# A change to a kernel

A Trainium2 kernel in Tile. Each change is traced through the code before it is run; then its result is given, and at the end why.

## The inputs

From the reference program:

~~~python
kernel_name = 'mk_perceiver_d1_seqx_r4_887c45'
~~~

The reference program's inputs, by name, type and shape:

~~~text
x: float32 [16, 64, 1024]
ctx_1024: float32 [16, 1601, 256]
mask_SxS2_ff0: float32 [64, 1601]
L0_attn_w_gate: float32 [2752, 1024]
L0_attn_w_up: float32 [2752, 1024]
L0_attn_w_down: float32 [1024, 2752]
L0_ffn_router_w: float32 [8, 1024]
L0_ffn_router_b: float32 [8]
L0_ffn_A: float32 [8, 16, 1024]
L0_ffn_Bm: float32 [8, 1024, 16]
~~~

## The kernel

This version passes the check below. Parts that the changes do not touch are left out, as marked.

~~~python
import math
from contextlib import ExitStack
import concourse.bass as bass
import concourse.tile as tile
from concourse import mybir
from concourse.masks import make_identity
from concourse._compat import with_exitstack
F32 = mybir.dt.float32
I32 = mybir.dt.int32
# ... lines 10 to 15 stand in the diff
PSUM = bass.MemoryType.PSUM
P = 128
B, S, D = 16, 64, 1024
T, C = 1601, 256
HD = 32
NT = B * S // P
NTC = (T + P - 1) // P
TL = T - (NTC - 1) * P
PARTS = [(0, 289), (289, 801), (801, 1089), (1089, T)]
NCH = len(PARTS)
I = 2752
IC = 344
NIC = I // IC
NH = D // P
NIB = (I + P - 1) // P
NCC = NIC // 2
NB = NIB // 2
PARTS_D = [(0, 3), (3, 6), (6, 9), (9, NB)]
HC = D // 2
WC = 3 * HC
GW, DW = NCC * (NH // 2) * IC, NB * HC
NU = 16
assert I % 2 == 0
K_ZERO = I // 2
E, R = 8, 16
SCALING = 8.0 / R
EPS = 1e-5
# ... lines 43 to 58 left out
):
    nc = tc.nc
    const = ctx.enter_context(tc.tile_pool(name="const", bufs=1))
    dram = ctx.enter_context(
        tc.tile_pool(name="dram", bufs=1, space=bass.MemoryType.DRAM)
    )
    small = ctx.enter_context(tc.tile_pool(name="small", bufs=4))
    ident = const.tile([P, P], F32, name="ident")
    make_identity(nc, ident)
    neg_half = const.tile([P, 1], F32, name="neg_half")
    nc.gpsimd.memset(neg_half, -0.5)
# ... lines 70 to 79 left out
    class Norm:
        def __init__(self, xt, name):
            self.xt, self.name = xt, name
            self.st = small.tile([P, 2, 6], F32, tag="st", name=f"st_{name}")
        def half(self, j):
            dve.bn_stats(self.st[:, j, :], self.xt[:, j * 512 : (j + 1) * 512])
        def end(self):
            name = self.name
            mv = small.tile([P, 2], F32, tag="mv", name=f"mv_{name}")
            dve.bn_aggr(mv, self.st)
            ve = small.tile([P, 1], F32, tag="ve", name=f"ve_{name}")
            dve.tensor_scalar(ve, mv[:, 1:2], EPS, None, ALU.add)
            rstd = small.tile([P, 1], F32, tag="rstd", name=f"rstd_{name}")
# ... lines 93 to 95 left out
    def new_pool(stack, name, bufs, side="left", space=bass.MemoryType.SB):
        return stack.enter_context(
            tc.tile_pool(name=name, bufs=bufs, side=side, space=space, reuse_waits="tile")
# ... lines 99 to 124 left out
    def sums_in(u):
        (w, _), n = sum_columns(u)
        sums[u] = twp.tile([P, 4, DW // NU], F32, tag="tw", name=f"tw{u}")[:, :, :n]
        pool.dma_start(sums[u], w)
    def sums_made(u):
        b11, b12, b21, b22 = (sums[u][:, j, :] for j in range(4))
        pool.tensor_tensor(b12, b12, b11, ALU.subtract)
        pool.tensor_tensor(b22, b22, b12, ALU.subtract)
        pool.tensor_tensor(b11, b22, b11, ALU.subtract)
        pool.tensor_tensor(b21, b21, b22, ALU.subtract)
    def sums_out(u):
        (_, t), _ = sum_columns(u)
        pool.dma_start(t, sums[u])
# ... lines 138 to 144 left out
    def load_kv(b):
# ... lines 146 to 148 left out
        for h in range(2):
            rows = ctx_t[b, h * P : (h + 1) * P]
# ... lines 151 to 167 left out
    def scaled_rows(i, norm, engine):
        xn = xnp.tile([P, 2, 4, 4, HD], F32, tag="xn", name=f"xn{i}")
# ... lines 170 to 186 left out
    class Group:
# ... lines 188 to 191 left out
        def scores(self, c, spare=False):
# ... lines 193 to 202 left out
            t0, t1 = PARTS[c]
# ... lines 204 to 210 left out
            for g in range(4):
                rows = slice(g * HD, (g + 1) * HD)
# ... lines 213 to 220 left out
        def masked(self, c, heads=range(4)):
            t0, t1 = PARTS[c]
            for g in heads:
                dve.tensor_tensor_reduce(
# ... lines 225 to 227 left out
                    scale=1.0,
# ... lines 229 to 231 left out
                    accum_out=self.mx[:, g, c : c + 1],
# ... lines 233 to 236 left out
        def softmax(self, g):
            act.activation(
                self.sc[g], self.sc[g], AF.Exp, bias=self.nm[:, g : g + 1], scale=1.0,
                accum_out=self.sums[:, g : g + 1],
            )
        def turn(self, heads):
            copies, rest = [], None
# ... lines 244 to 278 left out
        def keep(self):
# ... lines 280 to 293 left out
    def finish_tile(i, h, home=ps_t, tag="pt"):
        if h == 0:
            att[i] = xnp.tile([P, 2, 4, 4, HD], F32, tag="xn", name=f"att{i}")
        rows = att[i][:, h]
        pt = home.tile([P, 4, P], F32, tag=tag, name=f"pto{i}_{h}")
        for r in range(4):
            pe.transpose(
                pt[:, r, :], oT[i][:, h, r].rearrange("p b s -> p (b s)"), ident
            )
        def add():
            pool.tensor_tensor(
                rows, rows, rs_tok[i][:, h].unsqueeze(3).to_broadcast([P, 4, 4, HD]),
                ALU.mult,
            )
            xv = x[i].rearrange("p (h g r d) -> p h r g d", h=2, g=4, r=4)
            pool.tensor_tensor(xv[:, h], xv[:, h], rows, ALU.add)
        return (rows, pt.rearrange("p r (g d) -> p r g d", g=4)), add
# ... lines 311 to 314 left out
    norm = Norm(x[0], "q0")
    for j in range(2):
        norm.half(j)
    norm.end()
    xn = scaled_rows(0, norm, dve)
    warm = ps_t.tile([P, 4, P], F32, tag="pt", name="warm")
    for _ in range(24):
        pe.transpose(warm[:, 0, :], ident, ident)
    for h in range(2):
        turn_queries(0, xn, h)
    for group, c in [(groups[0], c) for c in range(NCH)] + [(groups[1], c) for c in range(2)]:
        group.scores(c, spare=c % 2 == 1)
        if c % 2 == 0:
            for _ in range(4):
                pe.transpose(group.ps[3][:, 3 * P :], ident, ident)
# ... lines 330 to 332 left out
    first, first_xn = (xnp, otp), {}
    for n in range(ng):
# ... lines 335 to 337 left out
        if m == 2 and i < NT:
# ... lines 339 to 341 left out
        if n == ng - 3:
            for j in range(2):
                x[j] = xp.tile([P, D], F32, tag="x", name=f"x{j}_f")
                sp_queue.dma_start(x[j], xs[j])
        for d in range(2):
            add = None
            long = (groups[n + 1], 2 * d + 1) if n + 1 < ng and n + d > 0 else None
            short = (groups[n + 1 + d], 2 - 2 * d) if n + 1 + d < ng else None
            if long:
                long[0].scores(long[1])
            if i < NT and d == 1 and m >= 6:
                turn_queries(i, xn, m - 6)
            if n > 8 and 3 <= 2 * m + d <= 4:
                copy, add = finish_tile(i - 2, 1 - d)
                act.copy(*copy)
            copies = group.turn((2 * d, 2 * d + 1))
            on_act = 3 if last else 5
            for copy in copies[:on_act]:
                act.copy(*copy)
            if long:
                long[0].masked(long[1], (3, 0, 1, 2))
            for copy in copies[on_act:]:
                dve.tensor_copy(*copy)
            if short:
                short[0].scores(short[1])
                short[0].masked(short[1])
            if d == 0:
                for g in (2, 3):
                    group.softmax(g)
            elif n + 1 < ng:
                for g in range(2):
                    groups[n + 1].softmax(g)
            if add:
                add()
            if n > 0:
# ... lines 377 to 387 stand in the diff
                if (m, d) in ((4, 0), (5, 0)):
                    norm.half(m - 4)
# ... lines 390 to 395 stand in the diff
                norm.half(0)
                norm.half(1)
                norm.end()
                dve.tensor_scalar(xn, x[d], norm.mean, norm.rstd, ALU.subtract, ALU.mult)
                first_xn[d] = xn
    early.close()
    ring = new_pool(ffn, "ring", 6)
    hsp = new_pool(ffn, "hS", 2)
    sp = {0: new_pool(ffn, "s0", 2)}
# ... lines 405 to 413 stand in the diff
        xdp = new_pool(ffn, "xd", 1)
        selp = new_pool(ffn, "sel", 1)
        mw = new_pool(ffn, "moe_w", 1)
        mp = new_pool(ffn, "moe", 1)
        rp = new_pool(ffn, "route", 2)
        marks = ps_o.tile([P, 512], F32, tag="po", name="marks").bitcast(I32)
        ra_sb = mw.tile([P, NH, E + E * R], F32, name="ra_sb")
        nc.scalar.dma_start(ra_sb, ra)
        bm_sb = mw.tile([E * R, D], F32, name="bm_sb")
# ... lines 423 to 431 stand in the diff
    A21 = S3
    PRODUCTS = {
        1: (A11, (0, 0)), 2: (A12, (0, 2)), 3: (S4, (0, 3)), 4: (A22, (1, 2)),
        5: (S1, (1, 1)), 6: (S2, (1, 3)), 7: (S3, (1, 0)),
    }
    ORDER = [6, 1, 2, 5, 7, 3, 4]
    def weight_part(k, quarter, c0, c1, name):
        w = ring.tile([P, WC], F32, tag="w", name=name)[:, : c1 - c0]
        summed, q = quarter
# ... lines 441 to 447 stand in the diff
            for j in range(4):
                pe.transpose(pt[:, j, :], src()[:, j * P : (j + 1) * P], ident)
# ... lines 450 to 479 stand in the diff
        for c in range(NCC):
            box = {}
            banks = {p: plan.hold("pg") for p in ORDER}
            held_u, opening = plan.hold("u"), plan.hold("opening")
            def unit(p, c=c, box=box):
                factor, quarter = PRODUCTS[p]
                w = weight_part(
                    k, quarter, c * 4 * IC, (c + 1) * 4 * IC, f"w_{name}_{c}_{p}"
                )
                pg = ps_g.tile([P, HC], F32, tag="pg", name=f"pg_{name}_{c}_{p}")
                box[p] = pg[:, :IC]
                for j in range(NH // 2):
                    pe.matmul(
                        box[p], hS[n][:, factor, j, :], w[:, j * IC : (j + 1) * IC],
                        start=(j == 0), stop=(j == NH // 2 - 1),
                    )
            def home(i, half, c=c):
                return s[i][:, (half * NCC + c) * IC : (half * NCC + c + 1) * IC]
            def summed(dst, q0, q1, box=box, c=c, home=home):
                if dst == "u":
                    box[dst] = tmu.tile([P, HC], F32, tag="u", name=f"u_{name}_{c}")[:, :IC]
                elif dst not in box and not gated:
                    box[dst] = home(*dst)
                elif dst not in box:
                    box[dst] = tmv.tile([P, IC], F32, tag="v", name=f"v_{name}_{c}_{dst}")
                if q1:
                    dve.tensor_tensor(box[dst], box[q0], box[q1], ALU.add)
                else:
                    act.copy(box[dst], box[q0])
            def end(dst, box=box, home=home):
                rows = home(*dst)
                if gated:
                    pool.tensor_tensor(rows, rows, box[dst], ALU.mult)
                else:
                    act.activation(rows, rows, AF.Silu)
            def sum_task(args, deps, frees=(), takes=None, engine="DVE", f=summed):
                return add(
                    engine, 0.44, lambda: f(*args), deps, 0, takes=takes, frees=frees
                )
            def ended(dst, dep, frees=None, c=c, f=end):
                i, half = dst
                done[i][half * NCC + c] = add(
                    "POOL" if gated else "ACT", 0.9 if gated else 0.44, lambda: f(dst),
                    [dep] + (gated or []), 0, frees=frees,
                )
            t = {}
            for j, p in enumerate(ORDER):
                t[p] = add(
                    "PE", 2.32, lambda p=p, f=unit: f(p),
                    first(p) + ([t[ORDER[j - 1]]] if j else []), rank,
                    takes=(banks[p], None if j else opening),
                    frees=(
                        opening if p == 7 else None,
# ... lines 533 to 535 left out
            c11, c12, c21, c22 = (i1, 0), (i1, 1), (i2, 0), (i2, 1)
            held = {q: plan.hold("v") if gated else None for q in (c11, c12, c21, c22)}
# ... lines 538 to 543 left out
                (c21, 7, "u"), [t["12"], t[7]], (banks[7], held_u), held[c21]
            )
            t["22"] = sum_task((c22, 5, c21), [t["21"]], banks[5], held[c22])
            ended(c22, t["22"], held[c22])
            ended(c12, sum_task((c12, 3, c12), [t["12"], t[3]], banks[3]), held[c12])
            ended(
                c21, sum_task((c21, 4, c21), [t["22"], t[4]], banks[4]), held[c21]
            )
        return done
# ... lines 553 to 559 stand in the diff
                if i == i1:
                    hS[n] = hsp.tile([P, 7, NH // 2, P], F32, tag="hS", name=f"hS{n}")
                pool.memset(s[i][:, I:], 0.0)
                if i not in first_xn:
                    nc.sync.dma_start(s[i][:, D : 2 * D], xs[i])
            if i == i1:
                held_h[n] = plan.hold("hS")
            t = add(
                "POOL", 0.1, start, after(i), rank,
                takes=held_h[n] if i == i1 else None,
            )
            if i == i2:
                t.deps.append(began)
# ... lines 573 to 580 stand in the diff
                    quad_turned(
# ... lines 582 to 588 stand in the diff
            return lambda: engine.tensor_tensor(
                *(hS[n][:, q].rearrange("p k t -> p (k t)") for q in (dst, q0, q1)), op
# ... lines 591 to 600 stand in the diff
        box = {}
        def magnitudes():
            for j, i in enumerate(pair):
                a[j] = selp.tile([P, I], F32, tag=f"a{j}", name=f"a{i}")
                rank = selp.tile([P, I], I16, tag=f"rank{j}", name=f"rank{n}_{j}")
                box[f"rank{j}"], box[f"keep{j}"] = rank, rank.bitcast(BF16)
                dve.tensor_scalar(
                    a[j].bitcast(I32), s[i][:, :I].bitcast(I32), 0x7FFFFFFF, None,
# ... lines 609 to 615 stand in the diff
            box["over"] = small.tile([P, 2], F32, tag="over", name=f"over{n}")
        t = add("DVE", 3.4, magnitudes, gated[pair[0]] + gated[pair[1]] + after, 1)
        upped = up([t])
        for bit in range(30, -1, -1):
            def below():
                dve.tensor_scalar(
                    box["junk0"], a[0], box["cand"][:, 0:1].bitcast(F32),
                    float(-K_ZERO), ALU.is_lt, ALU.add,
                    accum_out=box["over"][:, 0:1],
# ... lines 625 to 631 stand in the diff
                gone = marks[:, 2 * bit : 2 * bit + 2]
                dve.tensor_scalar(
                    gone, box["over"], 0.0, float(1 << bit), ALU.is_ge, ALU.mult
                )
                cand = small.tile([P, 2], I32, tag="cand", name=f"cand{n}_{bit}")
                dve.scalar_tensor_tensor(
                    cand, box["cand"], (1 << bit) >> 1, gone,
                    ALU.bitwise_or, ALU.bitwise_xor,
                )
                box["cand"] = cand
                box["over"] = small.tile([P, 2], F32, tag="over", name=f"over{n}_{bit}")
# ... lines 643 to 688 stand in the diff
                    rows, keep = (
                        q[:, :I].rearrange("p (h c) -> p h c", h=2)[
                            :, :, c * IC : (c + 1) * IC
                        ]
                        for q in (s[i], box[f"keep{j}"])
                    )
                    pool.tensor_tensor(rows, rows, keep, ALU.mult)
                deps = [t, upped[i][c], upped[i][NCC + c]]
                kept[i].append(add("POOL", 1.8, zero, deps, 0))
            marked[j] = kept[i]
            kept[i] = kept[i] * 2
        return kept, t
    def turned(pair, rank, upped):
        done = {i: [] for i in pair}
        for q in range(0, NIB, 4):
            n = min(4, NIB - q)
            chunks = range(q * P // IC, min(NIC - 1, ((q + n) * P - 1) // IC) + 1)
            for i in pair:
                box, px = {}, plan.hold("px")
                def turn(q=q, n=n, i=i, box=box):
                    pt = px_tile([P, 4, P], f"ptd_{i}_{q}")
                    for c in range(q, q + n):
                        pe.transpose(
                            pt[:, c - q, :], s[i][:, c * P : (c + 1) * P], ident
                        )
                    box["pt"] = pt
                def copy(q=q, n=n, i=i, box=box):
                    act.copy(
                        s[i][:, q * P : (q + n) * P],
                        box["pt"][:, :n, :].rearrange("p c t -> p (c t)"),
                    )
                t = add(
                    "PE", 0.12 * n + 0.1, turn, [upped[i][c] for c in chunks], rank, takes=px
                )
                done[i] += [add("ACT", 0.52, copy, [t], 0, frees=px)] * n
        return done
    def down(pair, n, rank, turns):
# ... lines 726 to 731 stand in the diff
            if quarter == S1:
                return box["S1"][:, b0 * P : b1 * P]
            i, half = {
                A11: (i1, 0), S2: (i1, 0), A12: (i1, 1), S4: (i1, 1), S3: (i2, 0),
                A22: (i2, 1),
            }[quarter]
            return s[i][:, (half * NB + b0) * P : (half * NB + b1) * P]
        def turned(i, half, j):
            b0, b1 = PARTS_D[j]
            return turns[i][half * NB + b0 : half * NB + b1]
        def summed(j, dst, q0, q1, op):
            if dst == S1 and "S1" not in box:
                box["S1"] = sump.tile([P, NB * P], F32, tag="S1", name=f"S1_{n}")
            pool.tensor_tensor(rows(dst, j), rows(q0, j), rows(q1, j), op)
        def unit(p, j):
            quarter, weight = PRODUCTS[p]
            b0, b1 = PARTS_D[j]
            if j == 0:
                box[p] = ps_g.tile([P, HC], F32, tag="pg", name=f"pd_{n}_{p}")
            if p == 1 and j == 0:
                for i in pair:
                    x[i] = xdp.tile([P, D], F32, tag=f"x{i % 2}", name=f"xd{i}")
                    nc.sync.dma_start(x[i], xs[i])
            w = weight_part(2, weight, b0 * HC, b1 * HC, f"w_d{n}_{p}_{j}")
            for b in range(b0, b1):
                pe.matmul(
                    box[p], rows(quarter, j)[:, (b - b0) * P : (b - b0 + 1) * P],
                    w[:, (b - b0) * HC : (b - b0 + 1) * HC],
                    start=(b == 0), stop=(b == NB - 1),
                )
        def task(engine, cost, f, args, deps, rank=0, **kw):
# ... lines 763 to 769 stand in the diff
            box["u"] = tmu.tile([P, HC], F32, tag="u", name=f"u_d{n}")
            act.copy(box["u"], box[1])
        def end_u():
            dve.tensor_tensor(box["u"], box[6], box["u"], ALU.add)
        def to_x(i, half, what, engine):
            xo = x[i][:, half * HC : (half + 1) * HC]
            engine.tensor_tensor(xo, box[what], xo, ALU.add)
        sums = {
            5: sum_tasks(
                S1, A21, A22, ALU.add, lambda j: turned(i2, 0, j) + turned(i2, 1, j)
            )
        }
        sums[7] = sum_tasks(
            S3, A11, A21, ALU.subtract, lambda j: [sums[5][j]] + turned(i1, 0, j)
        )
        t, parts = {}, []
        def product(p, ready):
            t[p] = []
            for j, (b0, b1) in enumerate(PARTS_D):
                deps = ready(j) + parts[-1:]
                t[p].append(
# ... lines 791 to 797 stand in the diff
        product(1, lambda j: turned(i1, 0, j))
        sums[6] = sum_tasks(
            S2, S1, A11, ALU.subtract, lambda j: [t[1][j], sums[5][j], sums[7][j]]
        )
        product(5, lambda j: [sums[5][j]])
        product(7, lambda j: [sums[7][j]])
        product(6, lambda j: [sums[6][j]])
        product(2, lambda j: turned(i1, 1, j))
        sums[3] = sum_tasks(
            S4, A12, S2, ALU.subtract, lambda j: [t[2][j], t[6][j], sums[6][j]]
        )
        product(3, lambda j: [sums[3][j]])
        product(4, lambda j: turned(i2, 1, j))
        rows_of = {11: (i1, 0), 12: (i1, 1), 21: (i2, 0), 22: (i2, 1)}
        ends = {}
        def added(q, what, frees=(), engine="DVE"):
            deps = ([ends[q]] if q in ends else []) + t[what][-1:]
            ends[q] = task(
                engine, 0.6 if engine == "DVE" else 1.25, to_x,
                (*rows_of[q], what, dve if engine == "DVE" else pool), deps, frees=frees,
            )
        added(11, 1)
        added(12, 5)
        added(22, 5, banks[5])
        added(22, 7)
        added(21, 7, banks[7])
        t["p1"] = task("ACT", 0.52, start_u, (), t[1] + [ends[11]], frees=banks[1], takes=held_u)
        t["u"] = [task("DVE", 0.6, end_u, (), t[6] + [t["p1"]], frees=banks[6])]
        for q in (12, 21, 22):
            added(q, "u", held_u if q == 22 else (), "POOL")
# ... lines 828 to 834 stand in the diff
            return rp.tile([P, width], F32, tag=name, name=f"{name}_{i}")
        def first_largest(v, nm, name):
            eq, n, one = row(f"eq{name}"), row(f"n{name}"), row(f"one{name}")
            dve.tensor_scalar(eq, v, nm, 0.0, ALU.add, ALU.is_equal)
            dve.tensor_tensor_scan(n, eq, eq, 0.0, ALU.add, ALU.max)
# ... lines 840 to 846 stand in the diff
                pe.matmul(
                    pl, h3T()[:, k, :], ra_sb[:, k, :],
                    start=(k == 0), stop=(k == NH - 1),
                )
# ... lines 851 to 857 stand in the diff
            p = row("p")
            act.activation(p, box["lg"], AF.Exp, bias=box["nm"], scale=1.0)
            box["p"] = p
        def choose():
            lg, nm = box["lg"], box["nm"]
            one1 = first_largest(lg, nm, "1")
            rest, m2, sel = row("rest"), row("m2", 1), row("sel")
            dve.scalar_tensor_tensor(rest, one1, LOWEST, lg, ALU.mult, ALU.add)
            dve.tensor_reduce(m2, rest, AX.X, ALU.max, negate=True)
            one2 = first_largest(rest, m2, "2")
            dve.tensor_tensor(sel, one1, one2, ALU.add)
            box["sel"] = sel
# ... lines 870 to 911 stand in the diff
        done = []
        for j in range(2):
            cols = slice(j * 512, (j + 1) * 512)
            py = plan.hold("px")
            def back(j=j, cols=cols):
                py = px_tile([P, 512], f"py{i}_{j}")
                pe.matmul(py, box["hwT"], bm_sb[:, cols], start=True, stop=True)
                box["py", j] = py
            def result(j=j, cols=cols):
                dve.scalar_tensor_tensor(
                    s[i][:, cols], box["py", j], box["norm"], x[i][:, cols],
                    ALU.mult, ALU.add,
                )
                nc.sync.dma_start(out[i * P : (i + 1) * P, cols], s[i][:, cols])
            tb = add("PE", 0.9, back, [t], 0, takes=py)
            done.append(add("DVE", 0.7, result, [tb], 0, frees=py))
        return done
    pairs = [(i, i + 1) for i in range(0, NT, 2)]
    order = ["g0", "u0", "g1", "d0", "u1", "g2", "g3", "d1", "u2", "d2", "u3", "d3"]
    rank = {name: 10 + 10 * j for j, name in enumerate(order)}
    gated = [gate(pairs[0], 0, rank["g0"], lambda i: [])]
    t = add("PE", 2.9, lambda: groups[-1].values(0, NTC), [], rank["g0"] - 5)
    t = add("ACT", 0.3, lambda: groups[-1].keep(), [t], 0)
    def end():
        for h in range(2):
            copy, add = finish_tile(NT - 1, h, ps_x, "px")
            act.copy(*copy)
            add()
        nc.sync.dma_start(xs[NT - 1], x[NT - 1])
# ... lines 941 to 946 stand in the diff
            pair, n, gated[n], chosen,
            lambda t: widen(1, n, pair, rank[f"u{n}"], f"u{n}", lambda p: t, t),
        )
        chosen = [t]
        turns = turned(pair, rank[f"d{n}"] - 1, kept)
        downed = down(pair, n, rank[f"d{n}"], turns)
        for i in pair:
            ends[i] = experts(i, downed[i])
        if n == 0:
            gated.append(
                gate(pairs[3], 3, rank["g3"], lambda i: ends[i - 6])
            )
    plan.run()
class Plan:
# ... lines 961 to 963 left out
    class Task:
        def __init__(self, engine, cost, emit, deps, rank, takes, margin):
            self.engine, self.cost, self.emit = engine, cost, emit
            self.deps, self.rank, self.takes, self.margin = list(deps), rank, takes, margin
            self.end = None
    def __init__(self, buffers):
        self.buffers, self.tasks = buffers, []
        self.hold = self.Hold
    def add(self, engine, cost, emit, deps, rank, takes=None, frees=None, margin=0.0):
        holds, frees = (
            [hold for hold in (h if isinstance(h, tuple) else (h,)) if hold]
            for h in (takes, frees)
        )
        task = self.Task(engine, cost, emit, deps, rank, holds, margin)
        for hold in frees:
            hold.freed_by = task
        self.tasks.append(task)
        return task
    def run(self):
        hop = 0.1
        waiting = {e: [] for e in ("PE", "DVE", "ACT", "POOL")}
        for n, task in enumerate(self.tasks):
            task.key = (task.rank, n)
            waiting[task.engine].append(task)
        for tasks in waiting.values():
            tasks.sort(key=lambda task: task.key)
# ... lines 990 to 992 left out
        def done(task, engine):
            hops = hop * (task.engine != engine)
            return task.end is not None and task.end + hops <= now + 1e-9
        def free_of(hold):
            held, count = taken[hold.kind], self.buffers[hold.kind]
            return len(held) < count or done(held[-count].freed_by, "")
        while left:
            started = False
            for engine, tasks in waiting.items():
                if free[engine] > now:
                    continue
                for task in tasks:
                    if not all(done(d, engine) for d in task.deps):
                        continue
                    if task.margin and any(d.end + task.margin > now for d in task.deps):
                        continue
                    if not all(free_of(hold) for hold in task.takes):
                        continue
                    for hold in task.takes:
                        taken[hold.kind].append(hold)
                    task.emit()
                    task.end = free[engine] = now + task.cost
                    tasks.remove(task)
# ... lines 1016 to 1032 left out
):
# ... lines 1034 to 1059 left out
    for name, a in laid_out.items():
# ... lines 1061 to 1063 left out
        args.append(nc.dram_tensor(f"in_{name}_dram", a.shape, dt, kind="ExternalInput").ap())
    args.append(nc.dram_tensor("out_0_dram", (B * S, D), F32, kind="ExternalOutput").ap())
# ... lines 1066 to 1069 left out
~~~

## The check

Each version is built for the chip and then run in the instruction-level simulator with its race detector on. The run must end, and the outputs must be finite and agree with the reference within bounds. A version can fail by a data race, a semaphore race, a deadlock, NaN or inf, wrong values, a read of memory that it has not written, or a refusal by the build. The simulator fills memory that was never written with NaN and refuses most reads of bytes that still belong to an earlier tile. Tile gives a tile its slot at its first write; tiles of one tag take their slots in the order in which the code first writes them, while other ready work may be reordered; a deadlock over slots is found when the kernel is built.

## Change 1, to the kernel above

~~~diff
--- before.py
+++ after.py
@@ -10,6 +10,7 @@
 BF16 = mybir.dt.bfloat16
 I16 = mybir.dt.int16
 U8 = mybir.dt.uint8
+I8 = mybir.dt.int8
 AF = mybir.ActivationFunctionType
 ALU = mybir.AluOpType
 AX = mybir.AxisListType
@@ -377,11 +378,6 @@
                 groups[n - 1].values(*((0, NTC // 2), (NTC // 2, NTC))[d])
                 if d == 1:
                     groups[n - 1].keep()
-            if d == 1 and 0 <= n - 3 < 3 * NU:
-                sums_made(n - 3)
-                sums_out(n - 3)
-            if d == 1 and 0 <= n - 2 < 3 * NU:
-                sums_in(n - 2)
             if i < NT:
                 if (m, d) == (4, 0):
                     norm = Norm(x[i], f"q{i}")
@@ -390,6 +386,11 @@
                 if (m, d) == (5, 1):
                     norm.end()
                     xn = scaled_rows(i, norm, pool)
+            if d == 1 and 0 <= n - 3 < 3 * NU:
+                sums_made(n - 3)
+                sums_out(n - 3)
+            if d == 1 and 0 <= n - 2 < 3 * NU:
+                sums_in(n - 2)
             if last:
                 xn = first[d].tile([P, D], F32, tag=("xn", "oT")[d], name=f"xn_f{d}")
                 norm = Norm(x[d], f"f{d}")
@@ -405,9 +406,9 @@
     ps_g = new_pool(ffn, "ps_g", 5, "left", PSUM)
     ps_x = new_pool(ffn, "ps_x", 2, "right", PSUM)
     tmu, tmv = new_pool(ffn, "tmu", 2), new_pool(ffn, "tmv", 3)
-    selp = mp = rp = sump = xdp = ra_sb = bm_sb = rb_sb = marks = None
+    selp = mp = rp = sump = xdp = ra_sb = bm_sb = rb_sb = ra_sums = marks = None
     def attention_over():
-        nonlocal selp, mp, rp, sump, xdp, ra_sb, bm_sb, rb_sb, marks
+        nonlocal selp, mp, rp, sump, xdp, ra_sb, bm_sb, rb_sb, ra_sums, marks
         late.close()
         sp[1] = new_pool(ffn, "s1", 4)
         sump = new_pool(ffn, "S1", 1)
@@ -423,9 +424,10 @@
         nc.scalar.dma_start(bm_sb, bm)
         rb_sb = mw.tile([P, E], F32, name="rb_sb")
         nc.scalar.dma_start(rb_sb, router_b.to_broadcast([P, E]))
+        ra_sums = mw.tile([P, E + E * R], F32, name="ra_sums")
     def px_tile(shape, name):
         return ps_x.tile(shape, F32, tag="px", name=name)
-    plan = Plan({"pg": 5, "px": 2, "u": 2, "v": 3, "hS": 2, "opening": 1})
+    plan = Plan({"pg": 5, "px": 2, "u": 2, "v": 3, "hS": 2, "opening": 1, "S1": 1})
     add = plan.add
     s, hS, held_h, hs, a, marked = {}, {}, {}, {}, {}, {0: [], 1: []}
     A11, A12, A22, S1, S2, S3, S4 = range(7)
@@ -441,7 +443,7 @@
         home = ts[k] if summed else (wg, wu, wd)[k]
         nc.sync.dma_start(w, home[q, :, c0:c1])
         return w
-    def quad_turned(src, dst, rank, name, after):
+    def quad_turned(src, dst, rank, name, after, takes=None):
         box, px = {}, plan.hold("px")
         def turn():
             pt = px_tile([P, 4, P], f"pt_{name}")
@@ -450,30 +452,51 @@
             box["pt"] = pt
         def copy():
             act.copy(dst(), box["pt"])
-        t = add("PE", 0.55, turn, after, rank, takes=px)
+        t = add("PE", 0.55, turn, after, rank, takes=(px, takes))
         return add("ACT", 0.55, copy, [t], 0, frees=px)
+    def measured(rows, junk, rank, name, after, margin=0.0, on_dve=False):
+        box = {}
+        def one(tag):
+            box[tag] = small.tile([P, 1], F32, tag=tag, name=f"{tag}_{name}")
+            return box[tag]
+        def stats(j):
+            if j == 0:
+                box["st"] = small.tile([P, 2, 6], F32, tag="st", name=f"st_{name}")
+            dve.bn_stats(box["st"][:, j, :], rows()[:, j * 512 : (j + 1) * 512])
+            if j == 1:
+                mv = small.tile([P, 2], F32, tag="mv", name=f"mv_{name}")
+                dve.bn_aggr(mv, box["st"])
+                dve.tensor_scalar(one("ve"), mv[:, 1:2], EPS, None, ALU.add)
+                dve.tensor_scalar(one("minus"), mv[:, 0:1], -1.0, None, ALU.mult)
+        def mean():
+            act.activation(
+                junk(), rows(), AF.Copy, scale=-1.0 / D, accum_out=one("minus")
+            )
+        def squares():
+            act.activation(
+                junk(), rows(), AF.Square, bias=box["minus"], scale=1.0,
+                accum_out=one("sq"),
+            )
+        def power():
+            if not on_dve:
+                pool.tensor_scalar(one("ve"), box["sq"], 1.0 / D, EPS, ALU.mult, ALU.add)
+            pool.tensor_tensor(one("rstd"), box["ve"], neg_half, ALU.pow)
+        if on_dve:
+            t = add("DVE", 0.7, lambda: stats(0), after[:1], rank, margin=margin)
+            t = add("DVE", 1.25, lambda: stats(1), after[1:] + [t], rank, margin=margin)
+            return box, add("POOL", 0.6, power, [t], rank)
+        t = add("ACT", 1.25, mean, after, rank, margin=margin)
+        t = add("ACT", 1.25, squares, [t], rank)
+        return box, add("POOL", 0.9, power, [t], rank)
     def normed(rows, xn, rank, name, after, margin=0.0):
-        box = {}
-        def stats():
-            st = small.tile([P, 2, 6], F32, tag="st", name=f"st_{name}")
-            for j in range(2):
-                dve.bn_stats(st[:, j, :], rows()[:, j * 512 : (j + 1) * 512])
-            mv = small.tile([P, 2], F32, tag="mv", name=f"mv_{name}")
-            dve.bn_aggr(mv, st)
-            ve = small.tile([P, 1], F32, tag="ve", name=f"ve_{name}")
-            dve.tensor_scalar(ve, mv[:, 1:2], EPS, None, ALU.add)
-            box.update(mv=mv, ve=ve)
-        def power():
-            rstd = small.tile([P, 1], F32, tag="rstd", name=f"rstd_{name}")
-            pool.tensor_tensor(rstd, box["ve"], neg_half, ALU.pow)
-            box["rstd"] = rstd
+        box, t = measured(rows, xn, rank, name, after, margin)
+        def shift():
+            box["shift"] = small.tile([P, 1], F32, tag="shift", name=f"shift_{name}")
+            pool.tensor_tensor(box["shift"], box["minus"], box["rstd"], ALU.mult)
         def scale():
-            dve.tensor_scalar(
-                xn(), rows(), box["mv"][:, 0:1], box["rstd"], ALU.subtract, ALU.mult
-            )
-        t = add("DVE", 1.75, stats, after, rank, margin=margin)
-        t = add("POOL", 0.6, power, [t], rank)
-        return add("DVE", 0.85, scale, [t], rank)
+            act.activation(xn(), rows(), AF.Identity, bias=box["shift"], scale=box["rstd"])
+        t = add("POOL", 0.3, shift, [t], rank)
+        return add("ACT", 1.1, scale, [t], rank)
     def widen(k, n, pair, rank, name, first, gated):
         i1, i2 = pair
         done = {i: [None] * NIC for i in pair}
@@ -553,7 +576,7 @@
     def gate(pair, n, rank, after):
         i1, i2 = pair
         engine, name, cost = (dve, "DVE", 0.62) if n == 0 else (pool, "POOL", 1.25)
-        turned = []
+        turned, ahead = [], 5 if n else rank
         for i in pair:
             def start(i=i):
                 s[i] = sp[i % 6 > 1].tile([P, NIB * P], F32, tag="s", name=f"s{i}")
@@ -573,8 +596,8 @@
             began = t
             if i not in first_xn:
                 t = normed(
-                    lambda i=i: s[i][:, D : 2 * D], lambda i=i: s[i][:, :D], min(rank, 2),
-                    f"f{i}", [t], 3.0,
+                    lambda i=i: s[i][:, D : 2 * D], lambda i=i: s[i][:, :D], ahead,
+                    f"f{i}", [t], 15.0,
                 )
             for half, q in enumerate((A11, A12) if i == i1 else (A21, A22)):
                 turned.append(
@@ -582,7 +605,7 @@
                         lambda i=i, half=half: first_xn.get(i, s[i])[
                             :, half * HC : (half + 1) * HC
                         ],
-                        lambda q=q: hS[n][:, q], rank, f"f{i}_{half}", [t],
+                        lambda q=q: hS[n][:, q], ahead, f"f{i}_{half}", [t],
                     )
                 )
         def summed(dst, q0, q1, op):
@@ -591,10 +614,10 @@
             )
         hs[n] = turned
         t11, t12, t21, t22 = turned
-        t1 = add(name, cost, summed(S1, A21, A22, ALU.add), [t21, t22], rank)
-        t2 = add(name, cost, summed(S2, S1, A11, ALU.subtract), [t1, t11], rank)
-        t3 = add(name, cost, summed(S3, A11, A21, ALU.subtract), [t1, t11], rank)
-        t4 = add(name, cost, summed(S4, A12, S2, ALU.subtract), [t2, t12], rank)
+        t1 = add(name, cost, summed(S1, A21, A22, ALU.add), [t21, t22], ahead)
+        t2 = add(name, cost, summed(S2, S1, A11, ALU.subtract), [t1, t11], ahead)
+        t3 = add(name, cost, summed(S3, A11, A21, ALU.subtract), [t1, t11], ahead)
+        t4 = add(name, cost, summed(S4, A12, S2, ALU.subtract), [t2, t12], ahead)
         ready = {1: t11, 2: t12, 3: t4, 4: t22, 5: t1, 6: t2, 7: t3}
         return widen(0, n, pair, rank, f"g{n}", lambda p: [ready[p]] + (p == 6) * [t1, t3], None)
     def drop_small(pair, n, gated, after, up):
@@ -609,7 +632,8 @@
                     ALU.bitwise_and,
                 )
             box["junk0"] = selp.tile([P, I], U8, tag="junk0", name=f"junk{n}")
-            box["junk1"] = selp.tile([P, I], U8, tag="junk1", name=f"junk1_{n}")
+            for j in range(2):
+                box[f"sign{j}"] = selp.tile([P, I], I8, tag=f"sign{j}", name=f"sign{n}_{j}")
             cand = small.tile([P, 2], I32, tag="cand", name=f"cand{n}")
             dve.memset(cand, 1 << 30)
             box["cand"] = cand
@@ -625,7 +649,7 @@
                 )
             def signs():
                 act.activation(
-                    box["junk1"], a[1], AF.Sign, bias=box["cand"][:, 1:2].bitcast(F32),
+                    box["sign1"], a[1], AF.Sign, bias=box["cand"][:, 1:2].bitcast(F32),
                     scale=-1.0, accum_out=box["over"][:, 1:2],
                 )
             def settle(bit=bit):
@@ -643,46 +667,51 @@
             t0 = add("DVE", 3.15, below, [t], 3)
             t1 = add("ACT", 2.8, signs, [t], 3)
             t = add("DVE", 0.35, settle, [t0, t1], 1)
+        def sign_sums(j, what):
+            box[what] = small.tile([P, 1], F32, tag=what, name=f"{what}{n}")
+            act.activation(
+                box[f"sign{j}"], a[j], AF.Sign, bias=box["cand"][:, j : j + 1].bitcast(F32),
+                scale=-1.0, accum_out=box[what],
+            )
+        def square_sums():
+            box["unequal"] = small.tile([P, 1], F32, tag="unequal", name=f"unequal{n}")
+            act.activation(
+                box["sign1"], box["sign1"], AF.Square, accum_out=box["unequal"]
+            )
         def one_short():
-            short = small.tile([P, 1], F32, tag="short", name=f"short{n}")
             thr1 = box["cand"][:, 1:2]
+            step = small.tile([P, 1], I32, tag="step", name=f"step{n}")
             dve.tensor_scalar(
-                box["junk1"], a[1], thr1.bitcast(F32), float(-K_ZERO), ALU.is_le,
-                ALU.add, accum_out=short,
-            )
-            step = small.tile([P, 1], I32, tag="step", name=f"step{n}")
-            dve.tensor_scalar(step, short, 0.0, None, ALU.is_lt)
+                step, box["unequal"], box["trial"], float(2 * (I - K_ZERO)),
+                ALU.subtract, ALU.is_gt,
+            )
             dve.tensor_tensor(thr1, thr1, step, ALU.add)
-        t = add("DVE", 3.5, one_short, [t], 2)
+        tb = add("ACT", 2.8, lambda: sign_sums(1, "trial"), [t], 2)
+        tb = add("ACT", 2.8, square_sums, [tb], 2)
+        ts1 = add("DVE", 0.4, one_short, [tb], 1)
+        tb = [
+            add("ACT", 2.8, lambda: sign_sums(0, "bal0"), [t], 2),
+            add("ACT", 2.8, lambda: sign_sums(1, "bal1"), [ts1], 2),
+        ]
         kept = {}
         for j, i in enumerate(pair):
-            def balance(j=j):
-                b = small.tile([P, 1], F32, tag="bal", name=f"bal{n}_{j}")
-                act.activation(
-                    box["junk1"], a[j], AF.Sign, bias=box["cand"][:, j : j + 1].bitcast(F32),
-                    scale=-1.0, accum_out=b,
-                )
-                box[f"bal{j}"] = b
             def ranks(j=j):
                 thr = box["cand"][:, j : j + 1].bitcast(F32)
-                eq = box["junk0"]
-                dve.tensor_scalar(eq, a[j], thr, None, ALU.is_equal)
-                dve.tensor_tensor_scan(box[f"rank{j}"], eq, eq, 0.0, ALU.add, ALU.max)
+                dve.tensor_scalar(box["junk0"], a[j], thr, None, ALU.is_equal)
+                dve.tensor_tensor_scan(
+                    box[f"rank{j}"], box["junk0"], box["junk0"], 0.0, ALU.add, ALU.max
+                )
             def keep(j=j):
-                rank, eq = box[f"rank{j}"], box["junk0"]
-                thr = box["cand"][:, j : j + 1].bitcast(F32)
+                rank = box[f"rank{j}"]
                 ties = small.tile([P, 1], F32, tag="ties", name=f"ties{n}_{j}")
                 dve.tensor_scalar(
                     ties, rank[:, I - 1 : I], box[f"bal{j}"], 0.5, ALU.subtract, ALU.mult
                 )
-                dve.scalar_tensor_tensor(eq, rank, ties, eq, ALU.is_gt, ALU.mult)
                 dve.scalar_tensor_tensor(
-                    box[f"keep{j}"], a[j], thr, eq, ALU.is_gt, ALU.add
-                )
-            if j == 0:
-                tb = [add("ACT", 2.8, lambda j=j, f=balance: f(j), [t], 2) for j in range(2)]
-            t = add("DVE", 7.6, ranks, [t] + tb[j:] + marked[j], 2)
-            t = add("DVE", 6.4, keep, [t, tb[j]], 2)
+                    box[f"keep{j}"], rank, ties, box[f"sign{j}"], ALU.is_gt, ALU.is_gt
+                )
+            t = add("DVE", 8.0, ranks, [t] + [ts1] * j + marked[j], 2)
+            t = add("DVE", 3.4, keep, [t, tb[j]], 2)
             kept[i] = []
             for c in range(NCC):
                 def zero(c=c, i=i, j=j):
@@ -726,6 +755,7 @@
         i1, i2 = pair
         box = {}
         banks = {p: plan.hold("pg") for p in PRODUCTS}
+        held_s = plan.hold("S1")
         held_u, opening = plan.hold("u"), plan.hold("opening")
         def rows(quarter, j):
             b0, b1 = PARTS_D[j]
@@ -763,7 +793,10 @@
             return add(engine, cost, lambda: f(*args), deps, rank, **kw)
         def sum_tasks(dst, q0, q1, op, deps):
             return [
-                task("POOL", 1.0, summed, (j, dst, q0, q1, op), deps(j), rank)
+                task(
+                    "POOL", 1.0, summed, (j, dst, q0, q1, op), deps(j), rank,
+                    takes=held_s if (dst, j) == (S1, 0) else None,
+                )
                 for j in range(len(PARTS_D))
             ]
         def start_u():
@@ -791,7 +824,7 @@
                     task(
                         "PE", 0.865 * (b1 - b0), unit, (p, j), deps, rank,
                         takes=() if j else (banks[p], opening if p == 1 else None),
-                        frees=opening if (p, j) == (6, 0) else None,
+                        frees={(6, 0): opening, (6, len(PARTS_D) - 1): held_s}.get((p, j)),
                     )
                 )
                 parts.append(t[p][-1])
@@ -828,7 +861,7 @@
         added(11, 2, banks[2])
         added(12, 3, banks[3])
         added(21, 4, banks[4])
-        return {i1: [ends[11], ends[12]], i2: [ends[22], ends[21]]}
+        return {i1: [ends[11], ends[12]], i2: [ends[21], ends[22]]}
     def experts(i, after):
         box = {}
         def row(name, width=E):
@@ -840,7 +873,10 @@
             dve.scalar_tensor_tensor(one, n, 1.0, eq, ALU.is_equal, ALU.mult)
             return one
         def h3T():
-            return s[i][:, D : 2 * D].rearrange("p (c t) -> p c t", c=NH)
+            if "xT" not in box:
+                xT = sump.tile([P, NB * P], F32, tag="S1", name=f"xT{i}")
+                box["xT"] = xT[:, :D].rearrange("p (c t) -> p c t", c=NH)
+            return box["xT"]
         def logits():
             pl = px_tile([P, E + E * R], f"pl{i}")
             for k in range(NH):
@@ -851,7 +887,14 @@
             box["pl"] = pl
         def biased():
             lg, nm = row("lg"), row("nm", 1)
-            dve.tensor_tensor(lg, box["pl"][:, :E], rb_sb, ALU.add)
+            adj = mp.tile([P, E + E * R], F32, tag=f"hw{i % 2}", name=f"adj{i}")
+            dve.scalar_tensor_tensor(
+                adj, ra_sums, norm["minus"], box["pl"], ALU.mult, ALU.add
+            )
+            dve.scalar_tensor_tensor(
+                lg, adj[:, :E], norm["rstd"], rb_sb, ALU.mult, ALU.add
+            )
+            box["adj"] = adj
             dve.tensor_reduce(nm, lg, AX.X, ALU.max, negate=True)
             box.update(lg=lg, nm=nm)
         def exponentials():
@@ -870,42 +913,46 @@
         def weigh():
             wt = row("wt")
             dve.tensor_tensor(wt, box["p"], box["sel"], ALU.mult)
-            hw = mp.tile([P, E, R], F32, tag="hw", name=f"hw{i}")
+            hw = box["adj"][:, E:].rearrange("p (e r) -> p e r", e=E)
             dve.tensor_tensor(
                 hw,
-                box["pl"][:, E:].rearrange("p (e r) -> p e r", e=E),
+                hw,
                 wt.unsqueeze(2).to_broadcast([P, E, R]),
                 ALU.mult,
             )
-            box.update(hw=hw, wt=wt)
+            box["wt"] = wt
         def normaliser():
-            den, rden, norm = row("den", 1), row("rden", 1), row("norm", 1)
+            den, rden, factor = row("den", 1), row("rden", 1), row("norm", 1)
             dve.tensor_reduce(den, box["wt"], AX.X, ALU.add)
             dve.reciprocal(rden, den)
-            dve.tensor_scalar(norm, rden, SCALING, None, ALU.mult)
-            box["norm"] = norm
+            dve.tensor_scalar(factor, rden, SCALING, norm["rstd"], ALU.mult, ALU.mult)
+            box["norm"] = factor
         def turn():
             ph = px_tile([P, P], f"ph{i}")
-            pe.transpose(ph, box["hw"].rearrange("p e r -> p (e r)"), ident)
+            pe.transpose(ph, box["adj"][:, E:], ident)
             box["ph"] = ph
         def copy():
             hwT = mp.tile([E * R, P], F32, tag="hwT", name=f"hwT{i}")
             act.copy(hwT, box["ph"])
             box["hwT"] = hwT
-        t = normed(lambda: x[i], lambda: s[i][:, :D], 1, f"m{i}", after)
+        norm, t = measured(
+            lambda: x[i], lambda: s[i][:, :D], 1, f"m{i}", after, on_dve=i >= NT - 2
+        )
         copies, pl, ph = [], plan.hold("px"), plan.hold("px")
-        for g in range(2):
+        xT, first = plan.hold("S1"), i % 2
+        for g in (first, 1 - first):
             copies.append(
                 quad_turned(
-                    lambda g=g: s[i][:, g * HC : (g + 1) * HC],
-                    lambda g=g: h3T()[:, 4 * g : 4 * g + 4, :], 0, f"m{i}_{g}", [t],
-                )
-            )
-        tl = add("PE", 2.1, logits, copies, 0, takes=pl)
-        tb = add("DVE", 0.4, biased, [tl], 1)
+                    lambda g=g: x[i][:, g * HC : (g + 1) * HC],
+                    lambda g=g: h3T()[:, 4 * g : 4 * g + 4, :], 0, f"m{i}_{g}",
+                    after[g : g + 1], xT if g == first else None,
+                )
+            )
+        tl = add("PE", 2.1, logits, copies, 0, takes=pl, frees=xT)
+        tb = add("DVE", 0.75, biased, [tl, t, summed_ra], 1, frees=pl)
         te = add("ACT", 0.6, exponentials, [tb], 0)
         t = add("DVE", 2.1, choose, [tb], 1)
-        t = add("DVE", 0.5, weigh, [te, t], 1, frees=pl)
+        t = add("DVE", 0.5, weigh, [te, t], 1)
         add("DVE", 0.6, normaliser, [t], 1)
         t = add("PE", 0.2, turn, [t], 0, takes=ph)
         t = add("ACT", 0.3, copy, [t], 0, frees=ph)
@@ -941,6 +988,19 @@
         attention_over()
     over = add("PE", 1.1, end, [t] + hs[0], rank["g0"] - 5)
     gated += [gate(pairs[n], n, rank[f"g{n}"], lambda i: [over]) for n in (1, 2)]
+    box_ra, held_ra = {}, plan.hold("px")
+    def sum_blocks():
+        dve.tensor_reduce(ra_sums, ra_sb.rearrange("p k e -> p e k"), AX.X, ALU.add)
+    def sum_rows():
+        ones = mp.tile([P, P], F32, tag="hwT", name="ones")
+        pool.memset(ones, 1.0)
+        box_ra["px"] = px_tile([P, E + E * R], "px_ra")
+        pe.matmul(box_ra["px"], ones, ra_sums, start=True, stop=True)
+    t = add("DVE", 1.3, sum_blocks, [over], rank["g1"], margin=30.0)
+    t = add("PE", 0.25, sum_rows, [t], rank["g0"], takes=held_ra)
+    summed_ra = add(
+        "ACT", 0.3, lambda: act.copy(ra_sums, box_ra["px"]), [t], rank["g0"], frees=held_ra
+    )
     ends, chosen = {}, []
     for n, pair in enumerate(pairs):
         kept, t = drop_small(
~~~

### Trace

1. Hunks, in order.
   - `I8` is added.
   - `sums_made/out/in` move below the norm work.
   - `ra_sums` gets a tile in `mw`. The plan gains `"S1": 1`.
   - `quad_turned` takes an extra hold.
   - `measured` is new, and `normed` moves to ACT and POOL.
   - `gate` uses rank `ahead` and margin 15.
   - `drop_small` has `sign0`, `sign1`, and `trial`/`unequal`/`bal0`/`bal1`.
   - `down` takes and frees `held_s`, and its return order changes.
   - `experts` turns raw `x[i]` into `xT` (tag `S1`), corrects logits through `ra_sums`, and keeps `adj` in `hw{i%2}`.
   - `sum_blocks`/`sum_rows` prepare `ra_sums`.

2. Moved sums. `sums_in(n-2)` still follows `sums_made/out(n-3)` in the same trip: n=2 loads 0, n=3 makes 0 and then loads 1, and n=50 makes 47. Only `norm`/`scaled_rows` now come earlier on POOL, and they share no tile with `sums[u]`. The order that matters is kept.

3. Mean and variance. `mean` accumulates x·(-1/D), so `minus` = -mean. `squares` accumulates (x+minus)². `power` forms sq/D+EPS and raises it to -0.5. `shift` = minus·rstd, and Identity gives x·rstd-mean·rstd. The `on_dve` path writes `ve` and `minus` in `stats(1)` before `power` reads `ve`. Its first half waits on `after[:1]`, the second on `after[1:]`. The values agree with the old form.

4. Does the junk output overwrite its source? In `gate`, source columns are 1024..2047 and output columns 0..1023. In `experts`, source is `x[i]` and output is `s[i][:, :D]`, which starts only when both halves of x are done. For i1 the last reader of its `s` is product 3, on which `ends[12]` depends. For i2 it is product 4, under `ends[21]`. Disjoint or already read.

5. Signs. Sign(thr-a) is -1 above thr, 0 at it, +1 below. With L, G, E the counts: trial=L-G, unequal=L+G, difference 2G. The test 2G > 2(I-K_ZERO) means G > I-K_ZERO, equal to L+E < K_ZERO, the old `short < 0`. `square_sums` in place reads `sign1` element by element and leaves 0 or 1, and `bal1` refills `sign1` after `ts1`.

6. `keep`: `(rank > ties) > sign`. Above thr: 0 or 1 > -1 is true. Below: never > 1. Equal: true if rank > ties. ties=(E-L+G)/2, so kept = G+E-ties = I/2. `sign{j}` is written by the `bal{j}` task, and `keep` waits on `tb[j]`. The output is the 2-byte view of `rank`, of equal element size, in step with its input. Values hold.

7. Logits. `ra_sums` first holds per-partition sums over k; the matmul with ones gives the total in every row, and `act.copy` stores it. `biased` waits for `summed_ra`. adj = pl - mean·sum(ra), and lg = rstd·adj + rb. The hidden part is adj·wt, with rstd returned through `factor`. The outer `norm` stays the box, because `normaliser` uses another name. `ra_sums` is assigned in `attention_over`, called in `end`, on which `over` and then `sum_blocks` depend. `ones` is [128,128], the shape of `hwT`. All bytes are written first.

8. Operand legality. `pool.tensor_scalar`, `pow` and `memset` work on SBUF only. `biased` reads PSUM once, with `ra_sums` in SBUF; the pointer scalars do not count as tensor inputs. `pe.transpose` reads `adj[:, E:]`, 128 columns at byte 32, aligned. Int8 is a supported width by the Trainium skill's VectorE operand page. No rule is broken.

9. Space in bytes per partition after `attention_over`:
   - ring 36864, hS 28672, s0 22528, s1 45056, S1 5632, xd 8192;
   - sel: a 22016, rank 11008, junk0 2752, signs 5504, in all 41280;
   - mw 4352+4096+32+544=9024; mp 544·2+512=1600; rp 16·32·2=1024;
   - tmu 4096, tmv 4128, const seen 544;
   - small: st 64, mx 64 and rs 128 plus 16 tags of 32, times 4 = 3072.

   The sum is 211712. The Trainium skill's SBUF page leaves about 208 KiB, about 212,800, so about 1,100 remain. Growth is 2752+544+576+640=4512. Lines 70 to 79 are left out, so a constant above about 1,100 bytes there would break this. No printed line shows one.

10. PSUM. `pl` is now freed by `biased`, after its only reads of the tile; `weigh` reads `adj` instead. `px_ra` takes one px hold and ACT frees it. No count grows: 5 + 2 banks plus `marks`.

11. S1 sharing. `S1_n` is taken at (S1, j=0) and freed at (6, last). Products run 1, 5, 7, 6, 2, 3, 4, and `S2` reads S1 before product 6. The last reader is inside the hold.

12. Only the first quad of each `experts` takes `xT`. Can the other quad be emitted first? For i1, `ends[11]` follows product 2 and `ends[12]` product 3, so half 0 is first. For i2, `ends[22]` follows the u sums after product 6 and `ends[21]` product 4, so half 1 is first. This matches `first = i % 2` and the reordered return, as far as data goes.

13. The hold can still delay the first quad. After product 6, 22 is ready at about 0.1+0.6+0.1+3.75=4.6 and `xT_i2` takes S1. Product 2 ends near 9.5, and i1's first quad is refused the hold. Product 3 ends near 19: i1's second quad, without a hold, is emitted, and its copy first writes `xT_i1`. That copy needs the release of `xT_i2` by `logits` of i2, whose remaining copy is emitted only after product 4 near 28.6. On ACT the waiting copy stands earlier in code order.

14. Is step 13 a cycle? `xT_i2` was first written before `xT_i1`, so tag order is kept. The later i2 copy is not a first write, and other ready work may be reordered ahead of a task waiting for a slot. The stalled `pt_m{i1}_1` keeps one px slot; i2's second quad and `pl` each need one at a time, and the other slot serves them. Then `logits` of i2 releases S1. i1's first quad, rank 0 on PE, is asked before POOL can take the next `S1`. The cycle closes only if ACT stays in code order.

15. `hw{i%2}`: adj of i+2 waits for the turn of i, an earlier chain. `small` tags have four slots; `minus` lives to `biased`, `rstd` to `normaliser`. At most two experts and short-lived gate norms overlap. No hoarding appears.

16. `gate` at rank 5: the turns write `hS[n]`, allocated in `start`, which owns the hold and is a dependency. The sums follow their turns. Order is intact.

17. Weighing. Arithmetic and initialised reads hold. The riskiest access is the first write of `xT_i1` by a quad without its hold; it is closed by the permitted reordering of the i2 copy. A slot deadlock found at the build is the leading alternative, then the thin space margin. The forecast is a pass with moderate confidence.

Verdict before the run: it passes the check (chance of passing: 64 in 100).

### Result

The version deadlocked.

~~~text
DeadlockException: Deadlock detected!
Tile s6_16180 (needed by I-16183, InstDMACopy from kernel.py::587) is waiting for a slot of tag 's' of pool 's0' (bufs=2); all of that tag's slots are held by s0_14003, s1_14006.
Tile xd2_16425 (needed by I-16426, InstDMACopy from kernel.py::784) is waiting for a slot of tag 'x0' of pool 'xd' (bufs=1); all of that tag's slots are held by xd0_15327.
Tile xd3_16427 (needed by I-16428, InstDMACopy from kernel.py::784) is waiting for a slot of tag 'x1' of pool 'xd' (bufs=1); all of that tag's slots are held by xd1_15329.
Tile xT0_15674 (needed by I-15675, InstTensorCopy from kernel.py::77) is waiting for a slot of tag 'S1' of pool 'S1' (bufs=1); all of that tag's slots are held by xT1_15606.
Tile w_u1_1_6_15895 (needed by I-15896, InstDMACopy from kernel.py::444) is waiting for a slot of tag 'w' of pool 'ring' (bufs=6); all of that tag's slots are held by w_u1_0_1_15718, w_u1_0_2_15746, w_u1_0_3_15842, w_u1_0_4_15865, w_u1_0_5_15785, w_u1_0_7_15809.
If the tiles on a line above must be live at the same time, raise bufs= for their tag or give some of them another tag.
  line 1126, in kernel: with tile.TileContext(nc) as tc:
~~~

## Trying a fix

Step 13 found it: xT0_15674 is written by the quad without the hold while xT1_15606 keeps S1's only slot. A quad must wait for its holder's copy. `sum_tasks` has the same slip: parts after j=0 can allocate `S1_n` without `held_s`.

~~~diff
--- before.py
+++ after.py
@@ -793,11 +793,11 @@
             return add(engine, cost, lambda: f(*args), deps, rank, **kw)
         def sum_tasks(dst, q0, q1, op, deps):
-            return [
-                task(
-                    "POOL", 1.0, summed, (j, dst, q0, q1, op), deps(j), rank,
+            made = []
+            for j in range(len(PARTS_D)):
+                made.append(task(
+                    "POOL", 1.0, summed, (j, dst, q0, q1, op), deps(j) + made[:1], rank,
                     takes=held_s if (dst, j) == (S1, 0) else None,
-                )
-                for j in range(len(PARTS_D))
-            ]
+                ))
+            return made
         def start_u():
             box["u"] = tmu.tile([P, HC], F32, tag="u", name=f"u_d{n}")
@@ -946,5 +946,5 @@
                     lambda g=g: x[i][:, g * HC : (g + 1) * HC],
                     lambda g=g: h3T()[:, 4 * g : 4 * g + 4, :], 0, f"m{i}_{g}",
-                    after[g : g + 1], xT if g == first else None,
+                    after[g : g + 1] + copies, xT if g == first else None,
                 )
             )
~~~

The second quad now follows the copy that first writes `xT`, so i1 cannot touch S1 before i2's `logits` is emitted. The down sums likewise follow the task with `held_s`. No tile or byte is added, and the new edges point only to earlier tasks. The remaining risk is a fault in the norms, selection or scarce slots that the deadlock hid. The trace found none, so a pass is likely. Chance of passing: 83 in 100.

The patched version passed the check.

The pass bears out that the first quad's hold now governs `xT`; the version was not run on a chip. The patch cures the fault for the check. "A quad must wait for its holder's copy" asks too much: the hold is already taken at the first quad's `turn`, and waiting for that task would do. The two hunks were run only together, and no line of the message names an `S1_n` tile, so the slip in `sum_tasks` is read from the code and not shown by the run. Its `made[:1]` also orders S2, S3 and S4, which need no hold.

## Why change 1 failed

The plan's `free_of` looks only at the holds in a task's `takes`, so here the quad that may write `xT` first needs the hold or a dependency on its holder. This comes from the printed plan, which models the release by `frees=xT` on `logits`. Before the change `h3T` lay in `s[i][:, D : 2 * D]`, so the two row blocks of a pair shared no slot there.

On a chip. The build stops while the instructions are being ordered, so no program exists and nothing reaches a chip.

The trace in hindsight. Step 13 found the place and the order of events. Step 14 went wrong in closing it: it took "other ready work may be reordered ahead" as a promise that the later i2 copy would pass the stalled one, although it named the condition itself: "The cycle closes only if ACT stays in code order". Here ACT stayed in code order. Step 17 then called the access "closed by the permitted reordering", which no line supports, and ranked the deadlock second. Step 11 checked that the last reader of `S1_n` is inside the hold but not that its first writer is: nothing tied the later parts of `sum_tasks` to the j=0 task. The space total of step 9 recounts to 211712, and the patched version, which adds no tile, was not refused for space.

To carry over. When a plan counts slots by holds and a tile moves into a tag with fewer slots than the chains that share it, check that every task that may write it first holds the slot or depends on one that does, and where an engine stays in code order do not count on reordering to get the releasing copy past a stalled one on it.
